# A change to a kernel

A Trainium2 kernel in raw Bass. Each change is traced through the code before it is run; then its result is given, and at the end why.

## The inputs

From the reference program:

~~~python
kernel_name = 'mk_adaln_d1_jaxref_r4_48d38d'
~~~

The reference program's inputs, by name, type and shape:

~~~text
L0_attn_x: float32 [4, 1024, 256]
L0_attn_w_qkv: float32 [768, 256]
L0_attn_b_qkv: float32 [768]
L0_attn_w_o: float32 [256, 256]
L0_attn_b_o: float32 [256]
L0_ffn_gate_weight: float32 [32, 256]
L0_ffn_e_score_correction_bias: float32 [32]
L0_ffn_experts_gate_up: float32 [32, 256, 256]
L0_ffn_experts_down: float32 [32, 256, 128]
L0_ffn_shared_gate_w: float32 [256, 256]
L0_ffn_shared_up_w: float32 [256, 256]
L0_ffn_shared_down_w: float32 [256, 256]
L0_c: float32 [4, 256]
L0_wmod: float32 [256, 1536]
~~~

## The kernel

This version passes the check below. Parts that the changes do not touch are left out, as marked.

~~~python
import itertools
from contextlib import ExitStack
import concourse.bass as bass
from concourse import mybir
from concourse.alu_op_type import AluOpType as ALU
ACT = mybir.ActivationFunctionType
F32 = mybir.dt.float32
BF16 = mybir.dt.bfloat16
I32 = mybir.dt.int32
AX = mybir.AxisListType
P = 128
B, S, D = 4, 1024, 256
H, HD = 16, 16
T = B * S
KC = D // P
CH = 512
TPC = CH // P
CPB = S // CH
# ... lines 19 to 22 left out
HALF = P // 2
TERMS = 3
QROWS = TERMS * HD
# ... lines 26 to 28 left out
E, TOPK = 32, 6
# ... lines 30 to 33 left out
ROUTED_SCALE = 2.5
WORD = 4
EBITS = 5
TILES = (T * TOPK - E) // P + E
CAP = T + P
LIST_ROWS = E * CAP + E * P
TARGET = D + E
ROW = D + 2 * E
RES_ROWS = T * TOPK + 2 * E * P
QH = S // 512
STEPS = QH * KT
RING = 3
AHEAD = 3
LAST = B * CPB - 1
WINDOW = 2 * STEPS
# ... lines 49 to 55 stand in the diff
FIRST_GUESS = 0x5F3759DF
ROUNDS = 3
CONSTS = 7 + WORD
VALS_LOADS = 2 * KC
QPART = S
GPART = 4 * QPART + KT * HG * 2 * HD
GU_PART = 10
# ... lines 63 to 65 left out
def wait(eng, sem, value):
    if not isinstance(value, int) or value > 0:
        eng.wait_ge(sem, value)
# ... lines 69 to 98 left out
def load_group(sp, env, b, g, first=0, end=LOADS):
    n = 0
    for r in range(TERMS):
        for q_or_k, (rows, parts) in enumerate((((env.qa, env.qb), Q_PART), ((env.ka, env.kb), K_PART))):
            for x in range(2):
                for to, part in zip(rows, parts):
# ... lines 105 to 114 left out
def projection_phase(nc, env):
    NCH = B * CPB
# ... lines 117 to 120 left out
    with ExitStack() as ctx:
        def sb(name, shape, dt):
            return ctx.enter_context(nc.sbuf_tensor(name, shape, dt))
# ... lines 124 to 131 left out
        xhat = sb("xhat", [P, 2, TPC, D], F32)
# ... lines 133 to 157 left out
        x_in, v_stored = ([env.sem(f"proj_{n}{u}") for u in range(CPB)] for n in ("x_in", "v_stored"))
# ... lines 159 to 167 left out
        def _(sp):
            def load(c, u):
                wait(sp, normed, c - 1)
# ... lines 171 to 181 left out
            def fetch_queries_keys(c):
                if c == CPB:
                    sp.wait_ge(env.key_ones, 2 * NG)
                    for j in range(QKT):
                        sp.wait_ge(qk_stored[j], 16 * CPB)
                    for u in range(CPB):
                        sp.wait_ge(v_stored[u], 16 * NG)
                load_group(sp, env, 0, 0, SHARE * (c - CPB), SHARE * (c - CPB + 1))
# ... lines 190 to 195 left out
            for c in range(NCH):
                if c + 2 < NCH:
                    load(c + 2, c % CPB)
                store(c, c // CPB, c % CPB)
                if c >= CPB:
# ... lines 201 to 203 left out
            for u in range(CPB):
                sp.wait_ge(v_stored[u], 16 * NG * B)
        @block.gpsimd
        def _(pool):
# ... lines 208 to 213 left out
            for h in range(NG):
                for x in range(2):
                    at = HALF * x + HALF // 2
                    wait(pool, env.key_ones, 2 * h + x)
# ... lines 218 to 226 left out
        def _(dve):
            LN_LINKS = 8
            def norm(c, b, u):
                chain = Chain(dve, ch, LN_LINKS * c)
                dve.wait_ge(x_in[u], 16 * (b + 1))
                for i in range(TPC):
                    ins = nc.vector.bn_stats(stats[:, u, i], xin[:, u, i])
                chain.link(ins)
# ... lines 235 to 237 left out
                wait(dve, turned, KC * (c - 1))
                for i in range(TPC):
                    ins = nc.vector.tensor_scalar(xhat[:, u, i], xin[:, u, i], mean[:, u, i:i + 1], rstd[:, u, i:i + 1],
                                                  ALU.subtract, ALU.mult)
                ins.then_inc(normed, 1)
# ... lines 243 to 269 left out
            def values(c, b, u):
                if isinstance(c, int) and c == 0:
                    dve.wait_ge(bv_in, 16)
                for n in range(2):
                    dve.wait_ge(v_done, 2 * c + n + 1)
                    if n == 0:
                        wait(dve, v_stored[u], 16 * NG * b)
# ... lines 277 to 280 left out
            def body(b, last):
                for u in range(CPB):
                    c = b * CPB + u
                    if not (last and u == CPB - 1):
# ... lines 285 to 298 left out
        def _(act):
# ... lines 300 to 302 left out
            def modulate(c, b, u):
                if isinstance(c, int) and c == 0:
                    act.wait_ge(chan_ok, 2)
                for k in range(KC):
                    act.wait_ge(turned, KC * c + k + 1)
                    if k == 0:
                        wait(act, v_done, 2 * (c - 1))
                    nc.scalar.activation(hT[:, u, k], psT[:, k], ACT.Identity, bias=env.modc[:, 0, k, bass.ds(b, 1)],
                                         scale=env.modc[:, 1, k, bass.ds(b, 1)]).then_inc(modulated, 1)
            def evacuate(c, j):
# ... lines 313 to 315 left out
                wait(act, qk_stored[j], 16 * c)
# ... lines 317 to 322 left out
            def body(b, last):
                for u in range(CPB):
                    c = b * CPB + u
                    if not (last and u == CPB - 1):
# ... lines 327 to 332 left out
                    if not (last and u == CPB - 1):
# ... lines 334 to 342 left out
        def _(pe):
            def turn(c, u):
                pe.wait_ge(normed, c + 1)
                wait(pe, modulated, KC * c)
                for k in range(KC):
                    for i in range(TPC):
                        mm = nc.tensor.transpose(psT[:, k, i * P:(i + 1) * P], xhat[:, u, i, k * P:(k + 1) * P],
                                                 env.ident[:])
                    mm.then_inc(turned, 1)
            def queries_keys(c, u):
                pe.wait_ge(modulated, KC * (c + 1))
                for j in range(QKT):
                    wait(pe, p0_ok, QKT * (c - 1) + j + 1)
# ... lines 356 to 379 left out
            def values(c, u):
                if isinstance(c, int) and c == 0:
                    pe.wait_ge(rows_ok, 1)
                for n in range(2):
                    wait(pe, v_ok, 2 * (c - 1) + n + 1)
# ... lines 385 to 389 left out
            def body(b, last):
                for u in range(CPB):
                    c = b * CPB + u
                    queries_keys(c, u)
                    if not (last and u == CPB - 1):
# ... lines 395 to 401 left out
class Ring:
    def __init__(self, pieces, total):
# ... lines 404 to 412 left out
        for step in range(STEPS * B * NG):
# ... lines 414 to 417 left out
            c, w = divmod(step, WINDOW)
            if c and w in HOSTED:
                take((c - 1, w))
def project_half(pe, env, c, half, to):
    if half == 0:
        pe.wait_ge(env.vals_ok, c + 1)
        pe.wait_ge(env.wo_ok, c // CPB + 1)
# ... lines 425 to 431 left out
def turn_half(pe, env, c, k, to):
    if k == 0:
        pe.wait_ge(env.h2_ok, c + 1)
    for i in range(TPC):
        mm = env.nc.tensor.transpose(to[:, i * P:(i + 1) * P], env.rows_of(c)[:, i, k * P:(k + 1) * P], env.ident[:])
# ... lines 437 to 455 left out
def turned_out(act, env, c, k, of):
    act.wait_ge(env.turned, KC * c + k + 1)
    if k == 0:
        wait(act, env.h2T_out, 16 * min(c, LAST - 1))
    env.nc.scalar.activation(env.h2T_of(c)[:, k], of, ACT.Copy).then_inc(env.h2T_ok, 1)
def half_scores(act, env, c, of):
    act.wait_ge(env.gated, c + 1)
    wait(act, env.sc_ok, c)
    env.nc.scalar.activation(env.bent[:], of[:, 0:TPC * E], ACT.Tanh, scale=0.5).then_inc(env.bent_ok, 1)
def route_part(dve, env, chain, c, d, of):
    v = env.nc.vector
    b = c // CPB
# ... lines 468 to 474 left out
    def largest(of, width, top=env.top):
        for i in range(TPC):
            ins = v.max(top[:, i], of[:, i, 0:width])
        return ins
    def strike(of, keys, left):
        for i in range(TPC):
            ins = v.match_replace(left[:, i], keys[:, i], of[:, i], STRUCK)
        return ins
    if c < LAST and (d == VALUES or 56 <= d < 70 or d in (100, 117)):
# ... lines 484 to 487 left out
    elif d in (48, 52):
# ... lines 489 to 491 left out
        pair = slice(half * TPC // 2, (half + 1) * TPC // 2)
        v.tensor_tensor(env.x2[:, TPC * c + 2 * half:TPC * c + 2 * half + 2], of.rearrange("p (i d) -> p i d", i=2),
                        env.xin[:, pair], ALU.add).then_inc(env.x2_ok, 1)
# ... lines 495 to 519 left out
    elif d == 59:
        ready()
        v.tensor_scalar(env.minus_half[:], env.var[:], -0.5, None, ALU.mult)
        then(v.tensor_scalar(env.guess[:], env.var[:].bitcast(I32), 1, None, ALU.arith_shift_right))
    elif d == 60:
        ready()
        then(v.tensor_scalar(env.rstd[:].bitcast(I32), env.guess[:], -1.0, float(FIRST_GUESS), ALU.mult, ALU.add))
# ... lines 527 to 543 left out
    elif d == 101 and c == LAST:
        dve.wait_ge(env.slot_read, LAST)
# ... lines 546 to 549 left out
    elif d == 102:
        if c == LAST:
# ... lines 552 to 556 left out
    elif d == 104:
        ready()
        then(v.tensor_copy(env.gkeys[:, :, 0:TOPG], env.top[:, :, 0:TOPG]))
# ... lines 560 to 573 left out
    elif d == 109:
        ready()
        then(v.tensor_copy(env.keys[:, :, 0:TOPK], env.top[:, :, 0:TOPK]))
# ... lines 577 to 582 left out
    elif d == 112:
        dve.wait_ge(env.sel_ok, c + 1)
        v.tensor_tensor_scan(env.rank[:].rearrange("p i e -> p (i e)"), env.ones[:, 0:TPC * E],
                             env.sel[:].rearrange("p i e -> p (i e)"), 0.0, ALU.mult, ALU.add)
        then(v.tensor_tensor(env.chosen[:], env.sc[:], env.sel[:], ALU.mult))
    elif d == 113:
        ready()
        then(v.tensor_reduce(env.wsum[:], env.chosen[:], AX.X, ALU.add))
    elif d == 114:
        ready()
        then(v.tensor_scalar(env.wsum[:], env.wsum[:], 1e-20, None, ALU.add))
    elif d == 115:
        ready()
        if c < LAST:
            v.reciprocal(env.wrec[:], env.wsum[:]).then_inc(env.wrec_ok, 1)
        else:
# ... lines 599 to 606 stand in the diff
    elif d == 116:
        dve.wait_ge(env.placed, c + 1)
        wait(dve, env.placed_read, c)
        then(v.tensor_tensor(env.slot[:], of[:, 0:TPC * E].rearrange("p (i e) -> p i e", i=TPC),
                             bc(env.following[:, c % 2].unsqueeze(1), TPC, E), ALU.add))
        v.tensor_tensor(env.following[:, (c + 1) % 2], of[:, TPC * E:(TPC + 1) * E], env.following[:, c % 2], ALU.add
                        ).then_inc(env.placed_read, 1)
    elif d == 118:
        ready()
        then(v.tensor_tensor(env.slot[:], env.slot[:], env.sel[:], ALU.mult))
    elif d == 119:
        ready()
        if c < LAST:
            wait(dve, env.slot_read, c)
            largest(env.slot, E, env.places).then_inc(env.slot_ok, 1)
        else:
# ... lines 623 to 629 stand in the diff
    HALF_PIECES = PIECES // QH
    COLS = HG * KT // QH
    PAIRS = HG // 2
    NGR = B * NG
    ALL = STEPS * NGR
    with ExitStack() as ctx:
        def sb(name, shape, dt):
            return ctx.enter_context(nc.sbuf_tensor(name, shape, dt))
# ... lines 638 to 642 left out
        spare_to = env.h2Ts[:, 0].rearrange("p k t -> p (k t)").bitcast(I32).rearrange("p (e f) -> p e f", e=E)
# ... lines 644 to 649 left out
        (scored, exp_ok, summed, piece_done, piece_read, max_ready, max_stored, max_there, o_read,
         o_stored, den_in, divided, inv_stored, ch) = (
            env.sem("att_" + n) for n in ("scored", "exp_ok", "summed", "piece_done", "piece_read",
                                          "max_ready", "max_stored", "max_there", "o_read", "o_stored", "den_in", "divided", "inv_stored", "chain"))
        env.inv_stored = inv_stored
        env.exp_ok, env.summed, env.piece_read, env.o_read, env.o_stored = exp_ok, summed, piece_read, o_read, o_stored
        loaded = env.loaded
        pads_built, spare_in, const_in = (env.sem("att_" + n) for n in ("pads_built", "spare_in", "const_in"))
        env.max_stored = max_stored
        env.const_in = const_in
        env.spare_in = spare_in
# ... lines 661 to 667 left out
        def chunk_at(step):
            c, w = divmod(step, WINDOW)
# ... lines 670 to 676 left out
        def _(sp):
# ... lines 678 to 713 left out
            def load_x(c):
                wait(sp, env.x2_ok, 2 * c)
                sp.dma_start(env.xin[:], x_d[c]).then_inc(env.x_in, 16)
            def load_values(c, to, of):
                b, u = divmod(c, CPB)
                for m in range(KC):
                    sp.dma_start(
                        to[:, m].rearrange("p (h a) -> p h a", h=H // CPB),
                        of[b, u * H // CPB:(u + 1) * H // CPB].rearrange("h (m r) d a -> m (r d) h a", m=KC)[m]
# ... lines 723 to 736 left out
            def finish_values(group):
# ... lines 738 to 740 left out
                if group % 2:
                    wait(sp, env.projected, 2 * c)
                    wait(sp, env.h2_ok, c)
                    load_values(c, env.vals, env.o_d)
                if group + 1 < NGR:
                    store_max(2 * group + 3)
                store_inverse(group)
                if group + 1 < NGR:
                    load_max(2 * group + 3)
# ... lines 750 to 761 stand in the diff
                    finish_values(group - 1)
                    b, g = divmod(group - 1, NG)
                    sp.wait_ge(summed, STEPS * group)
                    if b < B - 1:
                        load_group(sp, env, b + 1, g)
                    else:
                        load_gate_up(sp, env, GU_PART * g, GU_PART * (g + 1))
                if group % 2 and 0 <= c < LAST - 1:
# ... lines 770 to 777 stand in the diff
            for n in range(2):
                sp.wait_ge(env.h2T_out, 16 * (n + 1))
                sp.dma_start(env.h2Ts[:, n], env.h2T_d[n]).then_inc(env.h2T_in[n], 16)
            finish_values(NGR - 1)
        @block.gpsimd
        def _(pool):
# ... lines 784 to 786 left out
            g.memset(env.pad_row[:, 0:TARGET], 0.0).then_inc(pads_built, 1)
            g.iota(env.pad_row[:, TARGET:ROW].bitcast(I32), [[P, E]], base=T * TOPK, channel_multiplier=1
                   ).then_inc(pads_built, 1)
            g.iota(spare_to[:], [[P, E], [0, E]], base=T * TOPK + E * P, channel_multiplier=1).then_inc(pads_built, 1)
            g.memset(env.ones[:], 1.0).then_inc(env.consts, 1)
            g.iota(env.following[:, 0], [[CAP, E]], base=1, channel_multiplier=0, **floats).then_inc(env.consts, 1)
            g.iota(env.list_at[:], [[CAP, E]], base=1, channel_multiplier=0, **floats).then_inc(env.consts, 1)
            g.iota(env.pad_at[:], [[0, 1]], base=-1, channel_multiplier=1, **floats).then_inc(env.consts, 1)
            g.iota(env.tok6[:], [[TOPK * P - TOPK, TPC]], base=-1, channel_multiplier=TOPK, **floats).then_inc(env.consts, 1)
# ... lines 796 to 809 left out
            def inverse_deviations(c):
# ... lines 811 to 820 left out
                g.tensor_scalar(env.rstd[:].bitcast(I32), env.var[:].bitcast(I32), -0.5, float(FIRST_GUESS), ALU.mult,
# ... lines 822 to 828 left out
            def scale_out(b):
                pool.wait_ge(env.projected, 2 * CPB * b)
# ... lines 831 to 835 left out
                pool.wait_ge(env.bent_ok, c + 1)
                g.tensor_scalar(env.sc[:].rearrange("p i e -> p (i e)"), env.bent[:], 0.5, 0.5, ALU.mult, ALU.add
                                ).then_inc(env.sc_ok, 1)
                pool.wait_ge(env.sc_ok, c + 1)
                g.tensor_tensor(env.sfc[:], env.sc[:], env.ebias[:].unsqueeze(1).to_broadcast([P, TPC, E]), ALU.add
                                ).then_inc(env.sfc_ok, 1)
# ... lines 842 to 884 stand in the diff
            steps = Chain(dve, env.dve_chain)
            env.steps = steps
            v = nc.vector
            def piece_maximum(group, n):
                dve.wait_ge(piece_done, PIECES * group + n + 1)
                x, h, qh, qt, kh = piece_at(n)
                v.tensor_reduce(piece_max[:, qh, (x * PAIRS + h) * KT // QH + qt, kh:kh + 1], bank_of("piece", PIECES * group + n),
                                AX.X, ALU.max, negate=True).then_inc(piece_read, 1)
            def finish(k):
# ... lines 894 to 897 left out
                wait(dve, max_stored, 4 * 16 * k)
                v.transpose(neg_max_t[:], neg_max[:]).then_inc(max_ready, 1)
            def divide(group):
                dve.wait_ge(den_in, 16 * (group + 1))
                wait(dve, inv_stored, 16 * group)
# ... lines 903 to 931 left out
        def _(act):
            def copy_out(group, qh):
                act.wait_ge(summed, STEPS * group + KT * (qh + 1))
                if qh == 0:
                    wait(act, o_stored, 16 * 2 * HG * group)
                nc.scalar.activation(o_sb[:, :, qh * 32:(qh + 1) * 32], psO[:].rearrange("p (a r) -> p r a", r=HD),
                                     ACT.Copy).then_inc(o_read, 1)
            def beside(step, pair):
                c, w = chunk_at(step)
                if c >= 0 and pair == 1 and w in (TURN, TURN + 1):
                    turned_out(act, env, c, w - TURN, bank_of(c, w))
                if c >= 0 and pair == 1 and w == GATE:
                    half_scores(act, env, c, bank_of(c, w))
            for step in range(ALL):
                for pair in range(2):
                    act.wait_ge(scored, 2 * step + pair + 1)
                    if pair == 0:
                        wait(act, summed, step - 1)
                    nc.scalar.activation(probs[:, step % 2, 2 * pair:2 * pair + 2], psE[:, pair], ACT.Exp,
                                         scale=HD ** -0.5).then_inc(exp_ok, 1)
                    beside(step, pair)
# ... lines 953 to 959 left out
        def _(pe):
# ... lines 961 to 975 left out
            def piece(group, n):
# ... lines 977 to 980 left out
                rows = slice(HALF * x, HALF * x + QROWS)
                qt += qh * KT // QH
                nc.tensor.matmul(bank_of(*user), qa[g][rows, h, qt * P:(qt + 1) * P],
                                 ka[g][rows, h, kh * 512:(kh + 1) * 512], start=True, stop=True
                                 ).then_inc(piece_done, 1)
            def scores(step, g, s, pair):
                wait(pe, exp_ok, 2 * (step - 1) + pair + 1)
                qh, kt = s // KT, s % KT
                for q, k, rows in ((qa, ka, QROWS + 1), (qb, kb, QROWS)):
                    for x in (0, 1) if pair == 0 else (1, 0):
                        part = slice(HALF * x, HALF * x + rows)
                        mm = nc.tensor.matmul(psE[:, pair, x], k[g][part, pair, kt * P:(kt + 1) * P],
                                              q[g][part, pair, qh * 512:(qh + 1) * 512], start=(q is qa),
                                              stop=(q is qb))
                mm.then_inc(scored, 1)
            def weighted_values(step):
# ... lines 997 to 999 left out
                if kt == 0:
                    wait(pe, o_read, QH * group + qh)
                for h in range(HG):
                    x, pair = divmod(h, PAIRS)
                    mm = nc.tensor.matmul(psO[32 * h:32 * h + 32], va[g][:, kt, 32 * h:32 * h + 32],
                                          probs[:, s % 2, 2 * pair + x], start=(kt == 0), stop=(kt == KT - 1))
                mm.then_inc(summed, 1)
# ... lines 1007 to 1040 left out
                    piece(to, first + 2)
                    piece(to, first + 3)
                route_products(step)
            weighted_values(ALL - 1)
def load_gate_up(sp, env, first, end):
    sp.dma_start(env.gu_w[:, first:end], env.guT[first:end].rearrange("e (k p) n -> p e k n", p=P)).then_inc(env.gu_in, 16)
def scatter_chunk(nc, env, c, first=0, end=TPC * TOPK):
# ... lines 1048 to 1054 stand in the diff
    BANKS = 3
    ORDER = (LAST - 1, *range(LAST - 1), LAST)
    SP_PADS = 22
    ACT_PADS = 4
    STEPS_ALL = STEPS * B * NG
    with ExitStack() as ctx:
        def sb(name, shape, dt=F32):
            return ctx.enter_context(nc.sbuf_tensor(name, shape, dt))
# ... lines 1063 to 1068 left out
        table = sb("table", [P, 2, 2], I32)
        total, need_f, need_cum = (sb(n, [P, E]) for n in ("total", "need_f", "need_cum"))
        need_i = sb("need_i", [P, E], I32)
# ... lines 1072 to 1080 left out
        env.y_read, env.table_ok = y_read, table_ok
        def turned_of(n):
            c = ORDER[n]
            return env.h2T_of(c) if c >= LAST - 1 else h2Ts[:, (n - 1) % 2]
        def batch_number(n):
            return sum(ORDER[i] // CPB != ORDER[i - 1] // CPB for i in range(1, n + 1))
# ... lines 1087 to 1090 left out
        def pad(eng, e):
            end = eng.value_load(env.pad_slot[0:1, e:e + 1], min_val=0, max_val=LIST_ROWS - P)
            eng.dma_start(env.lists[bass.ds(end, P)], env.pad_row[:]).then_inc(env.pads_out, 16)
        @block.sync
        def _(sp):
            sp.wait_ge(env.spare_in, 16 * (E + 1))
            sp.wait_ge(env.vals_in, 16 * VALS_LOADS * (LAST + 1))
# ... lines 1098 to 1105 left out
        def _(pool):
            pool.wait_ge(env.routed, 1)
            scatter_chunk(nc, env, LAST)
        @block.scalar
        def _(act):
# ... lines 1111 to 1115 left out
            def gate_shared(n, m):
                act.wait_ge(gu_done, 2 * (SC * n + m) + 1)
                if m == 0:
                    wait(act, y_done, n - 1)
# ... lines 1120 to 1123 left out
            act.wait_ge(env.h2T_out, 16 * (LAST - 1))
            fetch(3)
            gate_shared(2, 0)
            for k in range(KC):
                turned_out(act, env, LAST, k, psT[:, k])
# ... lines 1129 to 1131 left out
            half_scores(act, env, LAST, psGP[:])
# ... lines 1133 to 1147 left out
        def _(dve):
# ... lines 1149 to 1154 left out
            def scale_shared(k):
# ... lines 1156 to 1158 left out
                v.tensor_tensor(env.wsd_g[k % 2][:], env.wsd[:], bc(env.modb[:, ORDER[n] // CPB, 3].unsqueeze(1), KC, D),
# ... lines 1160 to 1165 left out
            def add_shared(n):
                c = ORDER[n]
                dve.wait_ge(y_done, n + 1)
                x2 = env.x2[:, TPC * c:TPC * (c + 1)]
                v.tensor_tensor(x2, psX[:], x2, ALU.add).then_inc(y_read, 1)
            def part(d, of=None):
# ... lines 1172 to 1177 stand in the diff
                link(ins)
                link(v.tensor_tensor(env.xhat[:], env.xhat[:], bc(env.modb[:, B - 1, 2].unsqueeze(1), TPC, D), ALU.mult))
                v.tensor_tensor(env.last_rows[:, :, 0:D], env.xhat[:], bc(env.modb[:, B - 1, 1].unsqueeze(1), TPC, D),
                                ALU.add).then_inc(env.h2_ok, 1)
            scale_shared(0)
            for m in range(SC):
# ... lines 1184 to 1206 left out
            dve.wait_ge(env.placed_read, LAST + 1)
# ... lines 1208 to 1226 left out
            link(v.tensor_scalar(tile_c[:], tile_e[:, :, WORD - 1], float(CAP), None, ALU.mult))
# ... lines 1228 to 1238 left out
            add_shared(LAST)
        @block.tensor
        def _(pe):
            t_ = nc.tensor
            def shared_in(n, m, side):
                c = ORDER[n]
                if m == 0 and side == 0 and c < LAST - 1:
                    pe.wait_ge(h2T_in[(n - 1) % 2], 16 * ((n + 1) // 2))
                if m == 0 and side == 0 and c == LAST:
                    pe.wait_ge(env.h2T_ok, KC * (LAST + 1))
# ... lines 1249 to 1256 left out
            def shared_out(n):
                pe.wait_ge(wsd_ok, batch_number(n) + 1)
                pe.wait_ge(a_ok, SC * (n + 1))
                wait(pe, y_read, n)
# ... lines 1261 to 1273 left out
            pe.wait_ge(env.placed_read, LAST)
            shared_out(0)
            rest_in(1)
            for half in range(2):
                project_half(pe, env, LAST, half, psT[:, half])
# ... lines 1279 to 1282 left out
            for k in range(KC):
                turn_half(pe, env, LAST, k, psT[:, k])
# ... lines 1285 to 1287 left out
            gate(pe, env, LAST, psGP[:])
# ... lines 1289 to 1291 left out
            pe.wait_ge(env.bent_ok, LAST + 1)
            place(pe, env, LAST, psGP[:])
# ... lines 1294 to 1298 left out
            shared_out(LAST)
def expert_phase(nc, env, block):
    DEEP = 8
    STEPS = TILES + 3
    with ExitStack() as ctx:
        def sb(name, shape, dt=F32):
            return ctx.enter_context(nc.sbuf_tensor(name, shape, dt))
        gu_w = env.gu_w
        down_w = env.down_w
        place = env.wo_g[0:1].rearrange("o k d -> o (k d)").bitcast(I32).rearrange("o (t n) -> o t n", n=2)
        rows = [(env.rows if u < TPC else env.last_rows)[:, u % TPC] for u in range(DEEP)]
# ... lines 1310 to 1316 stand in the diff
        (place_in, x_done, x_ok, dest_ok, gu_done, silu_ok, act_ok, a_done, a_ok, y_done, y_ok,
         marked, released) = (env.sem("ex_" + n) for n in (
            "place_in", "x_done", "x_ok", "dest_ok", "gu_done", "silu_ok", "act_ok", "a_done", "a_ok",
            "y_done", "y_ok", "marked", "released"))
        rows_in, scattered = ([env.sem(f"ex_{n}{u}") for u in range(DEEP)] for n in ("rows_in", "scattered"))
        env.landed = scattered
        def over_steps(eng, body):
            for s in range(DEEP):
                body(s, s)
            with eng.Fori(1, TILES // DEEP) as i:
                for u in range(DEEP):
                    body(DEEP * i + u, u)
            for s in range(TILES // DEEP * DEEP, STEPS):
                body(s, s % DEEP)
        def exists(t):
            return not isinstance(t, int) or 0 <= t < TILES
        def experts(eng, carried=False):
            words = {}
            over = eng.alloc_register("word_over") if carried else None
            def expert(t, u, back):
                k, n = divmod(u - back + WORD - 1, WORD)
                if isinstance(t, int):
                    key = (t - u) // DEEP, k
# ... lines 1340 to 1343 left out
                elif carried and k == DEEP // WORD and key[0] in ("round", 0):
                    eng.reg_load(over, place[0:1, bass.ds(t - u + WORD * k, 1), 1])
# ... lines 1346 to 1348 left out
                else:
                    words[key] = eng.value_load(place[0:1, bass.ds(t - u + WORD * k, 1), 1], min_val=0,
# ... lines 1351 to 1354 left out
        def _(sp):
# ... lines 1356 to 1359 left out
            def body(t, u):
                if exists(t):
                    row = sp.value_load(place[0:1, bass.ds(t, 1), 0], min_val=0, max_val=LIST_ROWS - P)
                    wait(sp, x_done, t - DEEP + 1)
                    wait(sp, dest_ok, t - DEEP + 1)
                    sp.dma_start(rows[u], env.lists[bass.ds(row, P)]).then_inc(rows_in[u], 16)
            over_steps(sp, body)
        @block.tensor
        def _(pe):
            expert = experts(pe, carried=True)
            def body(t, u):
                if u == 0 and exists(t - 1):
                    expert(t, u, 1)
                if exists(t):
                    wait_rows(pe, t, u)
                    wait(pe, x_ok, t - 1)
                    for k in range(KC):
                        mm = nc.tensor.transpose(psX[:, u % 2, k * P:(k + 1) * P], rows[u][:, k * P:(k + 1) * P],
                                                 env.ident[:])
                    mm.then_inc(x_done, 1)
                if exists(t - 1):
# ... lines 1381 to 1383 left out
                    wait(pe, act_ok, t - 2)
                    for k in range(KC):
                        mm = nc.tensor.matmul(psGU[:, n, 0:2 * INTER], xT[:, n, k * P:(k + 1) * P],
                                              gu_w[:, bass.ds(e, 1), k].rearrange("p o n -> p (o n)"),
                                              start=(k == 0), stop=(k == KC - 1))
                    mm.then_inc(gu_done, 1)
                    if u + 1 < DEEP and exists(t):
                        expert(t + 1, u + 1, 1)
                if exists(t - 2):
                    pe.wait_ge(act_ok, t - 1)
                    wait(pe, a_ok, t - 3)
                    nc.tensor.transpose(psA[:, u % 2, 0:P], act_e[:, u % 2], env.ident[:]).then_inc(a_done, 1)
                if exists(t - 3):
# ... lines 1397 to 1399 left out
                    wait(pe, y_ok, t - 4)
                    nc.tensor.matmul(psY[:, n, 0:D], actT[:, n], down_w[:, bass.ds(e, 1)].rearrange("p o n -> p (o n)"),
                                     start=True, stop=True).then_inc(y_done, 1)
            def wait_rows(eng, t, u):
                eng.wait_ge(rows_in[u], 16 * (t // DEEP + 1) if isinstance(t, int) else (t - u) * (16 // DEEP) + 16)
# ... lines 1405 to 1407 left out
            pe.wait_ge(env.y_read, LAST + 1)
            over_steps(pe, body)
        @block.scalar
        def _(act):
            def body(t, u):
                if exists(t):
                    act.wait_ge(x_done, t + 1)
                    wait(act, gu_done, t - 1)
                    nc.scalar.activation(xT[:, u % 2], psX[:, u % 2, 0:D], ACT.Copy).then_inc(x_ok, 1)
                if exists(t - 1):
                    n = (u + 1) % 2
                    act.wait_ge(gu_done, t)
                    wait(act, act_ok, t - 2)
# ... lines 1421 to 1423 left out
        def _(dve):
            expert = experts(dve)
            def body(t, u):
                if exists(t - 2):
                    dve.wait_ge(a_done, t - 1)
                    wait(dve, y_done, t - 4)
                    nc.vector.tensor_copy(actT[:, u % 2], psA[:, u % 2, 0:P]).then_inc(a_ok, 1)
                if exists(t - 1):
                    n = (u + 1) % 2
                    dve.wait_ge(silu_ok, t)
                    wait(dve, a_done, t - 3 + 1)
                    nc.vector.tensor_tensor(act_e[:, n], psGU[:, n, INTER:2 * INTER], silu[:, n],
                                            ALU.mult).then_inc(act_ok, 1)
                if exists(t):
                    e = expert(t, u, 0)
                    dve.wait_ge(x_done, t + 1)
                    wait_round(dve, scattered[u], t, u)
                    both = rows[u][:, D:ROW].rearrange("p (k e) -> p k e", k=2)
                    nc.vector.tensor_copy(pair[:, u].unsqueeze(2), both[:, :, bass.ds(e, 1)].bitcast(I32)
                                          ).then_inc(dest_ok, 1)
                if exists(t - 3):
                    dve.wait_ge(y_done, t - 2)
                    n = (u - 3) % DEEP
                    dve.wait_ge(dest_ok, t - 2)
                    nc.vector.tensor_scalar(y[:, n], psY[:, (u + 1) % 2, 0:D], pair[:, n, 0:1].bitcast(F32), None,
                                            ALU.mult).then_inc(y_ok, 1)
            def wait_round(eng, sem, t, u):
                wait(eng, sem, 16 * (t // DEEP) if isinstance(t, int) else (t - u) * (16 // DEEP))
# ... lines 1452 to 1454 left out
        def _(pool):
            def body(t, u):
                if exists(t - 3):
                    n = (u - 3) % DEEP
                    pool.wait_ge(y_ok, t - 2)
                    pool.sem_inc(released, 1)
                    nc.gpsimd.indirect_dma_start(
                        env.results[:, :], bass.IndirectOffsetOnAxis(ap=pair[:, n, 1:2], axis=0), y[:, n], None
                        ).then_inc(scattered[n], 16)
            for u in range(CPB):
                pool.wait_ge(env.scattered[u], 16 * B * TPC * TOPK)
# ... lines 1466 to 1468 left out
def combine_phase(nc, env, block):
# ... lines 1470 to 1472 left out
    with ExitStack() as ctx:
        def sb(name, shape, dt=F32):
            return ctx.enter_context(nc.sbuf_tensor(name, shape, dt))
        most = BUFS * WIDE * TOPK * D
        six = env.wide[:, 0:most].rearrange("p (n i j d) -> p n i j d", n=BUFS, i=WIDE, j=TOPK)
# ... lines 1478 to 1480 left out
        results = env.results[0:T * TOPK].rearrange("(c i p j) d -> c p i j d", i=WIDE, p=P, j=TOPK)
        out = env.out.rearrange("(c i p) d -> c p i d", i=WIDE, p=P)
        @block.sync
        def _(sp):
            for u, landed in enumerate(env.landed):
                sp.wait_ge(landed, 16 * ((TILES - u + len(env.landed) - 1) // len(env.landed)))
            for c in range(NCH):
                u = c % BUFS
                wait(sp, added, c - BUFS + 1)
# ... lines 1490 to 1499 left out
        def _(dve):
            chain = Chain(dve, ch)
            v = nc.vector
            half = TOPK // 2
            for c in range(NCH):
                u, b = c % BUFS, c * WIDE * P // S
                dve.wait_ge(six_in[u], 16 * (c // BUFS + 1))
                chain.link(v.tensor_tensor(six[:, u, :, 0:half], six[:, u, :, 0:half], six[:, u, :, half:TOPK], ALU.add))
# ... lines 1508 to 1511 left out
                wait(dve, stored[u], 16 * (c // BUFS))
                v.tensor_tensor(result[:, u], six[:, u, :, 0], env.x2[:, WIDE * c:WIDE * (c + 1)], ALU.add
                                ).then_inc(added, 1)
def declare(nc, env, ctx):
    def sb(name, shape, dt):
        return ctx.enter_context(nc.sbuf_tensor(name, shape, dt))
    def dram(name, shape, dt):
        return nc.dram_tensor(name, shape, dt).ap()
    env.sem = lambda name: ctx.enter_context(nc.semaphore(name))
    env.wide = sb("wide", [P, E * KC * 2 * INTER + E * D], F32)
    env.qa, env.qb, env.ka, env.kb = ([env.wide[:, GPART * g + QPART * n:GPART * g + QPART * (n + 1)].bitcast(BF16)
                                       .rearrange("p (h t) -> p h t", h=HG // 2) for g in range(NG)] for n in range(4))
    env.va = [env.wide[:, GPART * g + 4 * QPART:GPART * (g + 1)].rearrange("p (k n) -> p k n", k=KT) for g in range(NG)]
    env.loaded = [env.sem(f"loaded{g}") for g in range(NG)]
    env.key_ones = env.sem("key_ones")
    env.ident = sb("ident", [P, P], F32)
    env.modc = sb("modc", [P, 2, KC, B], F32)
    env.modb = sb("modb", [P, B, 4, D], F32)
    env.mod_d = dram("modulation", (B, 4 * D), F32)
    env.qk_parts = dram("qk_parts", (2, 3, B, KC, P, S), BF16)
    env.v_d = dram("v_values", (B, NG, P, KT, HG * 2 * HD), F32)
    env.max_d = dram("maxima", (HG * KT, P // 32, 32), BF16)
    env.o_d = dram("o_sums", (B, H, HD, HD, S // HD), F32)
    env.inv_d = dram("inverse_sums", (B, H, HD, HD, S // HD), F32)
    env.den_d = dram("sums", (B, NG, HG, HD, S // HD), F32)
    env.h2T_d = dram("turned", (LAST - 1, P, KC, CH), F32)
    env.lists = dram("lists", (LIST_ROWS, ROW), F32)
    env.table_d = dram("tile_table", (2 * P, 2), I32)
    env.results = dram("results", (RES_ROWS, D), F32)
def declare_projection(nc, env, ctx):
    env.wqkv = ctx.enter_context(nc.sbuf_tensor("wqkv", [P, 3, KC, D], F32))
    env.bqk = ctx.enter_context(nc.sbuf_tensor("bqk", [P, 2, KC], F32))
    env.bv_bc = ctx.enter_context(nc.sbuf_tensor("bv_bc", [P, D], F32))
def declare_routing(nc, env, ctx):
    def sb(name, shape, dt=F32):
        return ctx.enter_context(nc.sbuf_tensor(name, shape, dt))
    for_sb = {"wo": [P, KC, D], "wsd": [P, KC, D], "bo_bc": [P, D], "gate_w": [P, KC, E], "ebias": [P, E],
              "wsg": [P, KC, 2 * SHARED], "pad_row": [P, ROW]}
    env.wo, env.wsd, env.bo_bc, env.gate_w, env.ebias, env.wsg, env.pad_row = (
        sb(name, shape) for name, shape in for_sb.items())
    env.nc = nc
    env.x2 = sb("x2", [P, T // P, D])
# ... lines 1554 to 1560 stand in the diff
    env.bo_g = sb("bo_g", [P, D])
    env.vals_inv = sb("vals_inv", [P, 2, KC, CH])
    env.vals, env.inv = env.vals_inv[:, 0], env.vals_inv[:, 1]
    env.h2T = sb("h2T", [P, KC, CH])
    env.h2Ts = sb("h2Ts", [P, 2, KC, CH])
    env.act_s = sb("act_s", [P, SHARED // P, CH])
    env.h2T_in = [env.sem(f"rt_h2T_in{u}") for u in range(2)]
    env.xin = sb("xin2", [P, TPC, D])
    env.xhat = env.vals.rearrange("p k n -> p (k n)").rearrange("p (i d) -> p i d", i=TPC)
    env.stats = sb("stats2", [P, TPC, 6])
    env.mean, env.diff, env.var, env.minus_half, env.rstd, env.newton, env.wsum, env.wrec, env.tok6 = (
        sb(n, [P, TPC]) for n in ("mean2", "diff2", "var2", "minus_half", "rstd2", "newton2", "wsum", "wrec", "tok6"))
    env.guess = sb("guess", [P, TPC], I32)
    env.sc, env.sfc, env.chosen, env.rank = (sb(n, [P, TPC, E]) for n in ("sc", "sfc", "chosen", "rank"))
    env.slot = env.sfc
    env.bent = sb("bent", [P, TPC * E])
    env.masked, env.unmasked = (sb(n, [P, TPC, E + KEYS - TOPK]) for n in ("masked", "unmasked"))
    env.gmax, env.gleft = (sb(n, [P, TPC, GROUPS + KEYS - TOPG]) for n in ("gmax", "gleft"))
    env.gmask, env.top, env.gkeys, env.keys, env.places = (
        sb(n, [P, TPC, KEYS]) for n in ("gmask", "top", "gkeys", "keys", "places"))
    env.sel = sb("sel", [P, TPC, E], BF16)
    env.following = sb("following", [P, 2, E])
    env.list_at, env.ones_e = (sb(n, [P, E]) for n in ("list_at", "ones_e"))
    env.pad_at = sb("pad_at", [P, 1])
    env.before, env.ones = (sb(n, [P, P], BF16) for n in ("before", "ones"))
    env.tile_no = sb("tile_no", [P, 2, WORD])
    env.shift_w = sb("shift_w", [P, WORD])
    env.scattered = [env.sem(f"scattered{u}") for u in range(CPB)]
    (env.vals_in, env.vals_ok, env.wo_ok, env.bo_ok, env.x_in, env.biased, env.projected, env.x2_ok, env.stats_ok,
     env.inverted, env.h2_ok, env.turned, env.h2T_ok, env.h2T_out, env.gated, env.bent_ok, env.sc_ok, env.sel_ok,
     env.placed, env.placed_read, env.routed, env.consts, env.zeroed, env.pool_chain, env.dve_chain, env.gu_in,
     env.down_in, env.pads_known, env.pads_out, env.table_out, env.sfc_ok, env.wrec_ok, env.slot_ok, env.slot_read) = (
        env.sem("rt_" + n) for n in (
        "vals_in", "vals_ok", "wo_ok", "bo_ok", "x_in", "biased", "projected", "x2_ok", "stats_ok", "inverted",
        "h2_ok", "turned", "h2T_ok", "h2T_out", "gated", "bent_ok", "sc_ok", "sel_ok", "placed", "placed_read",
# ... lines 1596 to 1602 stand in the diff
    declare(nc, env, ctx)
    with ExitStack() as projection_ctx:
        declare_projection(nc, env, projection_ctx)
        projection_phase(nc, env)
    with ExitStack() as routing_ctx, nc.Block(no_gpsimd_drain=True) as block:
        declare_routing(nc, env, routing_ctx)
        attention_phase(nc, env, block)
# ... lines 1610 to 1614 left out
def layout(given):
# ... lines 1616 to 1619 left out
    arrays = {
# ... lines 1621 to 1630 left out
        "wsgT": np.concatenate([given["L0_ffn_shared_gate_w"].T, given["L0_ffn_shared_up_w"].T], axis=1),
# ... lines 1632 to 1644 left out
    env = Env()
    env.x, env.cT, env.wmod, env.wqkvT = aps["x"], aps["cT"], aps["wmod"], aps["wqkvT"]
    env.bqk_d, env.bv_d, env.woT, env.bo_d = aps["bqk_d"], aps["bv_d"], aps["woT"], aps["bo_d"]
    env.gateT, env.ebias_d, env.wsgT, env.wsdT = aps["gateT"], aps["ebias_d"], aps["wsgT"], aps["wsdT"]
    env.guT, env.downT = aps["guT"], aps["downT"]
    env.out = nc.dram_tensor("out_0_dram", (T, D), F32, kind="ExternalOutput").ap()
# ... lines 1651 to 1654 left out
~~~

## The check

Each version is built for the chip and then run in the instruction-level simulator with its race detector on. The run must end, and the outputs must be finite and agree with the reference within bounds. A version can fail by a data race, a semaphore race, a deadlock, NaN or inf, wrong values, a read of memory that it has not written, or a refusal by the build. The simulator fills memory that was never written with NaN and refuses most reads of bytes that still belong to an earlier tile.

## Change 1, to the kernel above

~~~diff
--- before.py
+++ after.py
@@ -49,7 +49,7 @@
 DIVIDE = 5
 VALUES = 38
 PROJECT, TURN, GATE, PLACE = 11, 21, 23, 28
-SPLIT = 20
+PORTIONS = (0, 11, 15, 19, 24)
 KEYS = 8
 LOWEST = -3.0e38
 STRUCK = -3.2e38
@@ -599,8 +599,7 @@
             then(v.reciprocal(env.wrec[:], env.wsum[:]))
     elif d == 117:
         ready()
-        if c:
-            dve.wait_ge(env.scattered[(c - 1) % CPB], 16 * TPC * TOPK * ((c - 1) // CPB + 1))
+        dve.wait_ge(env.scattered[c % CPB], 16 * TPC * TOPK * (c // CPB))
         v.scalar_tensor_tensor(out=env.rows_of(c)[:, :, D:TARGET], in0=env.chosen[:], scalar=ROUTED_SCALE,
                                in1=bc(env.wrec[:].unsqueeze(2), TPC, E), op0=ALU.mult, op1=ALU.mult)
         v.tensor_tensor(env.rows_of(c)[:, :, TARGET:ROW].bitcast(I32), env.rank[:], bc(env.tok6[:].unsqueeze(2), TPC, E), ALU.add)
@@ -623,7 +622,7 @@
             then(largest(env.slot, E))
     elif d == 120 and c == LAST:
         ready()
-        v.tensor_scalar(env.slot6[:], env.top[:, :, 0:TOPK], -1.0, None, ALU.add).then_inc(env.routed, 1)
+        v.tensor_scalar(env.slot6_of(c), env.top[:, :, 0:TOPK], -1.0, None, ALU.add).then_inc(env.routed, 1)
         then(v.tensor_scalar(env.tok6[:], env.tok6[:], float(TOPK * CH), None, ALU.add))
 def attention_phase(nc, env, block):
     PIECES = HG * (S // P) * 2
@@ -750,12 +749,6 @@
                 if group % 2:
                     sp.wait_ge(inv_stored, 16 * 2 * (c + 1))
                     load_values(c, env.inv, env.inv_d)
-            def store_spare():
-                sp.wait_ge(pads_built, 3)
-                spare = env.lists[E * CAP:LIST_ROWS].rearrange("(k p) n -> p k n", p=P)
-                for k in range(E):
-                    sp.dma_start(spare[:, k, 0:TARGET], env.pad_row[:, 0:TARGET]).then_inc(spare_in, 16)
-                sp.dma_start(spare[:, :, TARGET:ROW], spare_to[:].bitcast(F32)).then_inc(spare_in, 16)
             for group in range(NGR):
                 c = group // 2 - 1
                 if group:
@@ -770,8 +763,6 @@
                     store_turned(c)
                 if group + 1 < NGR:
                     put_max(2 * (group + 1))
-                if group == 0:
-                    store_spare()
                 if group % 2 == 0 and c >= 0:
                     load_x(c + 1)
             sp.wait_ge(spare_in, 16 * (E + 1))
@@ -842,43 +833,59 @@
             def weights_and_places(c):
                 pool.wait_ge(env.wrec_ok, c + 1)
                 for i in range(TPC):
-                    g.tensor_scalar(env.rows[:, i, D:TARGET], env.chosen[:, i], env.wrec[:, i:i + 1], ROUTED_SCALE,
+                    g.tensor_scalar(env.rows_of(c)[:, i, D:TARGET], env.chosen[:, i], env.wrec[:, i:i + 1], ROUTED_SCALE,
                                     ALU.mult, ALU.mult)
                 for i in range(TPC):
-                    ins = g.tensor_scalar(env.rows[:, i, TARGET:ROW].bitcast(I32), env.rank[:, i], env.tok6[:, i:i + 1],
+                    ins = g.tensor_scalar(env.rows_of(c)[:, i, TARGET:ROW].bitcast(I32), env.rank[:, i], env.tok6[:, i:i + 1],
                                           None, ALU.add)
                 chain.link(ins)
                 chain.link(g.tensor_scalar(env.tok6[:], env.tok6[:], float(TOPK * CH), None, ALU.add))
                 pool.wait_ge(env.slot_ok, c + 1)
-                g.tensor_scalar(env.slot6[:], env.places[:, :, 0:TOPK], -1.0, None, ALU.add).then_inc(env.slot_read, 1)
+                g.tensor_scalar(env.slot6_of(c), env.places[:, :, 0:TOPK], -1.0, None, ALU.add).then_inc(env.slot_read, 1)
                 pool.wait_ge(env.slot_read, c + 1)
             def normalise(c):
                 b = c // CPB
-                if c:
-                    pool.wait_ge(env.scattered[(c - 1) % CPB], 16 * TPC * TOPK * ((c - 1) // CPB + 1))
+                wait(pool, env.scattered[c % CPB], 16 * TPC * TOPK * (c // CPB))
                 for i in range(TPC):
                     ins = g.tensor_scalar(env.xhat[:, i], env.x2[:, TPC * c + i], env.mean[:, i:i + 1],
                                           env.rstd[:, i:i + 1], ALU.subtract, ALU.mult)
                 chain.link(ins)
                 chain.link(g.tensor_tensor(env.xhat[:], env.xhat[:],
                                            env.modb[:, b, 2].unsqueeze(1).to_broadcast([P, TPC, D]), ALU.mult))
-                g.tensor_tensor(env.rows[:, :, 0:D], env.xhat[:],
+                g.tensor_tensor(env.rows_of(c)[:, :, 0:D], env.xhat[:],
                                 env.modb[:, b, 1].unsqueeze(1).to_broadcast([P, TPC, D]), ALU.add).then_inc(env.h2_ok, 1)
+            def scatter_portion(c, n):
+                if c >= 0:
+                    scatter_chunk(nc, env, c, PORTIONS[n], PORTIONS[n + 1])
+            def scatter_step_by_step(c):
+                for n in range(PORTIONS[0], PORTIONS[1]):
+                    pool.wait_ge(summed, WINDOW * (c + 2) - 1 + n)
+                    scatter_chunk(nc, env, c, n, n + 1)
+            pool.wait_ge(pads_built, 3)
             pool.wait_ge(env.const_in, 16 * 6)
             scale_out(0)
             add_bias(0)
+            spare = env.lists[E * CAP:LIST_ROWS].rearrange("(k p) n -> p k n", p=P)
+            for k in range(E):
+                pool.wait_ge(summed, k + 1)
+                pool.dma_start(spare[:, k, 0:TARGET], env.pad_row[:, 0:TARGET]).then_inc(spare_in, 16)
+            pool.dma_start(spare[:, :, TARGET:ROW], spare_to[:].bitcast(F32)).then_inc(spare_in, 16)
             for c in range(LAST):
                 multiply_values(c)
-                if c:
-                    scatter_chunk(nc, env, c - 1, SPLIT)
+                scatter_portion(c - 1, 1)
                 inverse_deviations(c)
                 normalise(c)
                 if c % CPB:
                     scale_out((c + 1) // CPB)
                 add_bias(c + 1)
+                scatter_portion(c - 1, 2)
                 scores(c)
+                scatter_portion(c - 1, 3)
                 weights_and_places(c)
-                scatter_chunk(nc, env, c, 0, SPLIT if c < LAST - 1 else TPC * TOPK)
+                if c < LAST - 1:
+                    scatter_step_by_step(c)
+                else:
+                    scatter_chunk(nc, env, c)
         @block.vector
         def _(dve):
             chain = Chain(dve, ch)
@@ -1048,7 +1055,7 @@
     for n in range(first, end):
         i, j = divmod(n, TOPK)
         nc.gpsimd.indirect_dma_start(
-            env.lists[:, :], bass.IndirectOffsetOnAxis(ap=env.slot6[:, i, j:j + 1], axis=0),
+            env.lists[:, :], bass.IndirectOffsetOnAxis(ap=env.slot6_of(c)[:, i, j:j + 1], axis=0),
             env.rows_of(c)[:, i, :], None).then_inc(env.scattered[c % CPB], 16)
 def closing_phase(nc, env, block):
     SC = SHARED // P
@@ -1172,6 +1179,7 @@
                 route_part(dve, env, steps, LAST, d, of)
             def normalise():
                 dve.wait_ge(env.inverted, 1)
+                dve.wait_ge(env.scattered[LAST % CPB], 16 * TPC * TOPK * (LAST // CPB))
                 for i in range(TPC):
                     ins = v.tensor_scalar(env.xhat[:, i], env.x2[:, TPC * LAST + i], env.mean[:, i:i + 1],
                                           env.rstd[:, i:i + 1], ALU.subtract, ALU.mult)
@@ -1310,7 +1318,7 @@
         xT = sb("ex_xT", [P, 2, D])
         silu, act_e, actT = (sb(n, [P, 2, INTER]) for n in ("ex_silu", "ex_act", "ex_actT"))
         y = env.vals_inv[:].rearrange("p n k t -> p (n k t)").rearrange("p (n d) -> p n d", n=DEEP)
-        pair = sb("ex_pair", [P, DEEP, 2], I32)
+        pair = env.places[:, 0:2].rearrange("p i k -> p (i k)").bitcast(I32).rearrange("p (u n) -> p u n", n=2)
         mark = env.lists_mark
         psX, psGU, psA, psY = (ctx.enter_context(nc.psum_tensor(n, [P, 2, 512], F32)) for n in (
             "ex_psX", "ex_psGU", "ex_psA", "ex_psY"))
@@ -1554,7 +1562,7 @@
     env.gu_w = env.wide[:, 0:E * KC * 2 * INTER].rearrange("p (e k n) -> p e k n", e=E, k=KC)
     env.down_w = env.wide[:, E * KC * 2 * INTER:].rearrange("p (e n) -> p e n", e=E)
     env.rows, env.last_rows = (sb(n, [P, TPC, ROW]) for n in ("rows", "last_rows"))
-    env.slot6 = sb("slot6", [P, TPC, TOPK], I32)
+    env.slot6 = sb("slot6", [P, 2, TPC, TOPK], I32)
     env.pad_slot = sb("pad_slot", [P, E], I32)
     env.lists_mark = sb("lists_mark", [P, 2])
     env.wo_g = sb("wo_g", [P, KC, D])
@@ -1596,7 +1604,8 @@
         "routed", "consts", "zeroed", "pool_chain", "dve_chain", "gu_in", "down_in", "pads_known", "pads_out",
         "table_out", "sfc_ok", "wrec_ok", "slot_ok", "slot_read"))
     env.h2T_of = lambda c: env.h2T[:] if c < LAST else env.xin[:].rearrange("p i d -> p (i d)").rearrange("p (k t) -> p k t", k=KC)
-    env.rows_of = lambda c: env.rows if c < LAST else env.last_rows
+    env.rows_of = lambda c: env.last_rows if c % 2 else env.rows
+    env.slot6_of = lambda c: env.slot6[:, c % 2]
 def declare_closing(nc, env, ctx):
     env.wsd_g = [env.wo, ctx.enter_context(nc.sbuf_tensor("wsd_g", [P, KC, D], F32))]
 def build(nc, env, ctx):
~~~

### Trace

1. The hunks in order.
 - Constants: `SPLIT = 20` becomes `PORTIONS = (0, 11, 15, 19, 24)`.
 - `d == 117`: the wait on `scattered[(c - 1) % CPB]` becomes `scattered[c % CPB]`, 384 per earlier chunk of the same parity.
 - `d == 120`: the target is `slot6_of(c)`.
 - SP: `store_spare` and its call go, with its `pads_built` wait of 3.
 - Pool: `rows_of(c)` and `slot6_of(c)` replace single buffers. `normalise` waits for chunk c-2. Scatters are split into portions, some behind `summed`. The 33 spare stores move to Pool.
 - `scatter_chunk`: offsets come from `slot6_of(c)`.
 - Closing `normalise`: a `scattered[LAST % CPB]` wait is added.
 - Expert: `pair` is a view of `places`.
 - Declarations: `slot6` doubles; `rows_of` goes by parity; `slot6_of` is new.

2. Sizes. S = 1024 and B = 4 give LAST = 7 and TPC = 4, with 24 scatters per chunk, or 384 counts. KT is 8, so STEPS = 16 and WINDOW = 32. With `c = group // 2 - 1` there are 16 groups, so ALL = 256 steps. `chunk_at` is partly left out; `wait summed 32(c+2)-1` agrees with chunk c being routed in window c+1.

3. Is every scatter issued once? For c=0, `scatter_portion(-1, ..)` does nothing; `scatter_step_by_step(0)` issues n = 0..10. Iteration c=1 issues 11..14, 15..18 and 19..23 of chunk 0, total 24. The middle c=3 finishes chunk 2 likewise. At c=6 chunk 5 is finished, then `scatter_chunk(nc, env, c)` issues all of chunk 6. Chunk 7 comes in the closing phase. The totals 16·B·TPC·TOPK = 1536 per semaphore still hold.

4. Does `normalise(c)` overwrite rows that a scatter still reads? For c=1 the buffer is `last_rows` and the wait value is 0: no earlier scatter has used it. For c=2 the wait is `scattered[0]` ≥ 384; chunk 0's last portion was issued in iteration 1, so the count can be reached, and chunk 2 has issued nothing yet, so no other increments can fill it. For c=6 the wait is 1152, from chunks 0, 2 and 4. The Trainium skill's DMA page warns that two DMAs in flight on one semaphore can satisfy a partial count; here each wait is for everything issued on that semaphore, so it means all have landed.

5. PE also reads `rows_of(c)[:, i, ...]` in `turn_half`. Reuse is two chunks later. PE's turns of chunk c-2 lead through `h2T_ok`, the gate, `bent_ok`, then Pool's `scores(c-2)` wait on `bent_ok`. Pool is past that before `normalise(c)`.

6. `slot6_of(c)` is rewritten in `weights_and_places(c)`, after `normalise(c)` saw chunk c-2 landed. The new scatters read it after `pool.wait_ge(env.slot_read, c + 1)`. The delayed portions of c-1 sit between `add_bias(c + 1)` and `weights_and_places(c)`, reading the other half of `slot6` and the other rows buffer. Iteration c writes neither.

7. Handover to DVE for chunk 7. The closing `normalise` writes `last_rows`, last used by chunk 5, and now waits `scattered[1]` ≥ 384·3 = 1152, from chunks 1, 3, 5. Chunk 7's scatter follows `routed`, so it cannot contribute. `d == 120` writes `slot6[:, 1]` after the same wait at 117. The old wait on chunk 6 is gone; chunk 6 reads `rows` and `slot6[:, 0]`, which DVE does not touch there. Does `tok6` lose its ordering? Pool's last add to `tok6` is chained before its `slot_read` increment, and `dve.wait_ge(env.slot_read, LAST)` at d == 101 needs all seven.

8. Can the `summed` waits hold up PE in a circle? `scatter_step_by_step(5)` ends at 224 - 1 + 10 = 233, step 232, offset 8 of window 7. PE's first need of Pool's next work is `vals_ok` for `project_half`, at PROJECT = 11. c=0 ends at 73, offset 8 of window 2, the same distance. Bias and scaling for that chunk precede the scatters (`add_bias(c + 1)`). SP's `h2_ok` wait of c in `finish_values` concerns a `normalise` already past. DVE leaves VALUES and 56..69 to Pool when c < LAST, and those come later than piece 36. The largest value is below 256, so no wait is unreachable.

9. Spare stores: waits `summed` 1..32 fall in window 0, after `scale_out(0)` and `add_bias(0)`. Chunk 0's values are needed in window 1 only, so nothing PE needs before step 32 stands behind them. `pads_built` reaches 3 from one memset and two iotas, all earlier on Pool, and the wait covers `pad_row` and `spare_to`. 32 + 1 DMAs give 16·33, what SP waits for. `spare_to` lies in `h2Ts[:, 0]`, refilled by SP only after `sp.wait_ge(spare_in, 16 * (E + 1))`. The last store has 128·32 = 4096 runs of 128 bytes; over 16 engines that is 256 each, and both shapes are [128, 32, 32]. The spare region starts at E·CAP, outside the lists the scatters address.

10. The removed SP block took the `pads_built` wait with it. Later readers of `pad_row` in `pad` run in the closing phase; SP has waited `spare_in` first, which follows Pool's own wait. ACT's waits before its pads are left out in part, but `bent_ok`-side and DVE-side signals descend from Pool work after that wait.

11. `pair`: `places[:, 0:2]` is 2·8 = 16 words, contiguous, giving [P, 8, 2] as int32, the old shape and dtype; the offset operand `pair[:, n, 1:2]` stays [P, 1] int32. Is `places` still read? Pool's last read increments `slot_read` to 7, and DVE waited for 7 at d == 101. Chunk 7 puts its maxima in `env.top`, since the `else` branch calls `largest(env.slot, E)`. DVE writes each pair before its reads, behind `dest_ok`, as named.

12. Space: `slot6` grows by 96 bytes per partition and `pair` frees 64 in the expert phase. The exact totals cannot be formed because several allocations are left out. Whether an unseen attention buffer aliases `last_rows` or `places` is also undecided by the printed lines; both appear as own allocations.

13. Weighing. No count, buffer parity or wait examined leads to a failure. The riskiest new access is DVE's write of `last_rows` for chunk 7, closed by the added `scattered[LAST % CPB]` wait of 1152; next is the reuse of `places`, closed by the `slot_read` wait. The remaining doubt is SBUF space and the unseen lines. The forecast is a pass.

Verdict before the run: it passes the check (chance of passing: 84 in 100).

### Result

The version passed the check. It also gave the right result on a Trainium2 chip.

## Why change 1 passed

A near version failed with a data race:

~~~text
RaceCondition: Single-core race (core 0)
WRITE(last_rows) without proper synchronization with prior op READ(last_rows) that updates scattered1 to 864, but this WRITE only waited on scattered1 >= 768. The prior op is SDMA packets on SWDGE queue 0 (qPoolDynamic) engines 0,1,2,3,4,5,6,7,8,9,10,11,12,13,14,15 (#160 on engine 0).
Prior Instruction I-3149 :  PL DMACopy out=[dt.float32@lists_set:[[320, 139264], [1, 320]]] in=[dt.float32@last_rows_set:[[1280, 128], [1, 320]], dt.int32@slot6_set+29:[[48, 128], [1, 1]], R[Pool_last_index_3147]] queue=qPoolDynamic mode=Copy oob_is_err=True cce_op=AluOpType.bypass single_packet=False ant_dge_precooked=False  update:S[scattered1]+=16
[cut]
~~~

From that version to this one:

~~~diff
--- before.py
+++ after.py
@@ -1180,4 +1180,5 @@
             def normalise():
                 dve.wait_ge(env.inverted, 1)
+                dve.wait_ge(env.scattered[LAST % CPB], 16 * TPC * TOPK * (LAST // CPB))
                 for i in range(TPC):
                     ins = v.tensor_scalar(env.xhat[:, i], env.x2[:, TPC * LAST + i], env.mean[:, i:i + 1],
~~~

The place most easily broken is the handover of `last_rows` from Pool to DVE. `env.rows_of = lambda c: env.last_rows if c % 2 else env.rows` makes chunks 1, 3 and 5 scatter from the buffer that the closing `normalise` fills for chunk 7. Pool's own wait in `normalise(5)` is 384·2 = 768, which covers chunks 1 and 3 only.

The added `dve.wait_ge(env.scattered[LAST % CPB], 16 * TPC * TOPK * (LAST // CPB))` asks for 16·4·6·3 = 1152, that is all of chunks 1, 3 and 5. It stands before the DVE write to `env.last_rows[:, :, 0:D]`.

The near version lacks only this line. Its message shows a read of `last_rows` by I-3149 that takes `scattered1` to 864, and a write that had waited only for 768. 864 is 768 plus six increments of 16, so I-3149 is scatter n = 5 of chunk 5; `slot6_set+29` agrees, as 24 + 5. The message does not print the writing instruction; the closing `normalise` is the likely one. The wait at `d == 117` also asks for 1152 but comes after that write.

The deciding rule comes from the message: a write by another engine than the one that issued the DMA needs a wait that covers the earlier DMA's read. The DMA page agrees that only a full completion count says a DMA is done.

The trace in hindsight. The forecast was right. Step 7 decided it: it found the added wait of 384·3 = 1152 for chunks 1, 3 and 5, and step 13 named it as closing the riskiest access. Step 6 is false in "The delayed portions of c-1 sit between `add_bias(c + 1)` and `weights_and_places(c)`": `scatter_portion(c - 1, 1)`, n = 11 to 14, comes before `inverse_deviations(c)` and `normalise(c)`. Its conclusion holds, since chunk c uses the other halves. In step 8, "piece 36" rests on no printed line. Steps 2, 10 and 12 rested partly on left-out lines; the pass settles step 12's doubts on space and on `last_rows` or `places` sharing bytes, and step 10's about the pads, as far as the check reaches. The chip run gave the right result.

To carry over. When a scatter's source buffer becomes double-buffered by chunk parity and another engine takes over for the last chunk, check that this engine's first write waits for every scatter from that same buffer, not only for the count the earlier engine had waited for.
